# A change to a kernel

A Trainium2 kernel in raw Bass. Each change is traced through the code before it is run; then its result is given, and at the end why.

## The inputs

From the reference program:

~~~python
kernel_name = 'mk_xattn_ffn_d2_seqx_r8_2e4a65'
~~~

The reference program's inputs, by name, type and shape:

~~~text
x: float32 [16, 128, 128]
ctx_768: float32 [16, 128, 96]
L0_xattn_wq: float32 [128, 128]
L0_xattn_bq: float32 [128]
L0_xattn_wk: float32 [96, 128]
L0_xattn_bk: float32 [128]
L0_xattn_wv: float32 [96, 128]
L0_xattn_bv: float32 [128]
L0_xattn_wo: float32 [128, 128]
L0_xattn_bo: float32 [128]
L0_ffn_gate_w: float32 [8, 128]
L0_ffn_We: float32 [8, 128, 128]
L1_xattn_Wq: float32 [128, 1024]
L1_xattn_Wk: float32 [96, 1024]
L1_xattn_Wv: float32 [96, 1024]
L1_xattn_Wo: float32 [1024, 128]
L1_xattn_bo: float32 [128]
L1_xattn_q_down: float32 [128, 32]
L1_xattn_q_up: float32 [32, 1024]
L1_xattn_q_alpha: float32 [1]
L1_xattn_k_down: float32 [96, 32]
L1_xattn_k_up: float32 [32, 1024]
L1_xattn_k_alpha: float32 [1]
L1_xattn_v_down: float32 [96, 32]
L1_xattn_v_up: float32 [32, 1024]
L1_xattn_v_alpha: float32 [1]
L1_xattn_o_down: float32 [1024, 32]
L1_xattn_o_up: float32 [32, 128]
L1_xattn_o_alpha: float32 [1]
L1_xattn_Wk_ipa: float32 [96, 1024]
L1_xattn_Wv_ipa: float32 [96, 1024]
L1_ffn_router_w1: float32 [128, 128]
L1_ffn_router_w2: float32 [128, 16]
L1_ffn_w1: float32 [16, 128, 256]
L1_ffn_w2: float32 [16, 128, 256]
L1_ffn_w3: float32 [16, 256, 128]
~~~

## The kernel

This version passes the check below. Parts that the changes do not touch are left out, as marked.

~~~python
from contextlib import ExitStack
import concourse.bass as bass
from concourse import mybir
F32 = mybir.dt.float32
BF16 = mybir.dt.bfloat16
I32 = mybir.dt.int32
ALU = mybir.AluOpType
ACT = mybir.ActivationFunctionType
X = mybir.AxisListType.X
B, S, D = 16, 128, 128
C = 96
H = 16
# ... lines 13 to 29 left out
def after(eng, sem, value):
    if not isinstance(value, int) or value >= 1:
        eng.wait_ge(sem, value)
def there(b):
    return not isinstance(b, int) or 0 <= b < B
def there_expert(e):
    return not isinstance(e, int) or e < E1
def build_program(nc, T, out):
    with ExitStack() as ctx:
# ... lines 39 to 42 left out
        banks = ctx.enter_context(nc.psum_tensor("bank", [128, 8, BANK], F32))
        bank = [banks[:, n, :] for n in range(8)]
# ... lines 45 to 59 left out
        class Arena:
# ... lines 61 to 63 left out
            def again(self, first=0, end=None):
                self.at, self.end = first, end or self.size
            def take(self, shape, dt=F32):
# ... lines 67 to 71 left out
                assert self.at + words <= self.end, (self.at + words, self.end)
# ... lines 73 to 81 left out
        xT = sb("xT", [128, 2, 128])
# ... lines 83 to 118 left out
        lg = work.take([128, 4, E0])
# ... lines 120 to 185 left out
        ew_last = [work.take([128, words]) for e in range(4)]
        ohw_1 = work.take([128, 8, 2, 128])
        eo_1 = work.take([128, 4, 2, D])
        ctx_flat = ctx_all[:, :, :].rearrange("p b c -> p (b c)")
        ew_all = ew_first + [ctx_flat[:, words * e:words * e + words] for e in range(2)] + ew_early + ew_last
        xT4s = (xT4_early, xT4)
        xn_half, xgT = (xn_0, xn_1), (xgT_0, xgT_1)
        probs = sb("probs", [128, 2, 128])
        ex_max = sb("ex_max", [128, 2, 1])
        ex_sum = sb("ex_sum", [128, 2, 1])
        top = sb("top", [128, 2, CAP])
        top_at = sb("top_at", [128, 2, CAP], mybir.dt.uint32)
        top_at_f = sb("top_at_f", [128, 2, CAP])
        slot = sb("slot", [128, 2, 2, 2, E1])
        tok_i = sb("tok_i", [128, 1], I32)
        tok = sb("tok", [128, 1])
        e_mask = sb("e_mask", [128, E1])
        b_mask = sb("b_mask", [128, HB])
        b_pick = sb("b_pick", [128, HB], BF16)
        block = ctx.enter_context(nc.Block())
        made = named(sem, "made", "ext consts vm ident hmask masks cols bias_w bias_p bias")
        got = named(sem, "got", "x0 x1 x2 x3 ctx0 ctx1 ctx2 ctx3 qkv0 attn0 ffn0 attn1 route ew_first ew_ctx ew_early ew_last")
        x_in, ctx_in = (got.x0, got.x1, got.x2, got.x3), (got.ctx0, got.ctx1, got.ctx2, got.ctx3)
        ln = named(sem, "ln", "stats mv veps rstd")
        A = named(sem, "a", "ctx_tr cT xn xb tr xT qkv q_sb q_bf k_sb vm km qm smax maxed negT negT_sb "
                            "score exp pv rsum o proj x_new stats")
        F = named(sem, "f", "gate_tr gateT lower xn tr xT logit step ex ya yb ys0 ys1 sum x_new stats")
        W = named(sem, "w", "turned downT alpha ctx made taken added")
        Z = named(sem, "z", "xn xb tr xT q q_sb k0 k1 k0_sb k1_sb ki v v_sb vi0 vi1 score ipa_max maxed ipa_exp ipa_step ipa_p "
                            "exp sum rsum norm turned p_sb p_odd o o_sb proj x_new stats")
        R = named(sem, "r", "wide count tok picks xn tr xT hid th h logit max ex step topx top turned slot")
        G = named(sem, "g", "told oh got xg")
        X1 = named(sem, "x", "gv tanh a h eo eo_sb ohw")
        Y = named(sem, "y", "part sum x_new stored")
        def down_rows(n):
            return slice(0, RANK) if n == 0 else slice(C, C + RANK)
        FOLD_BANK = (0, 4, 5, 6, 0, 4, 0, 1, 2, 3, 0)
        KEYS_TAKEN, VALUES_TAKEN, IPA_K_TAKEN, ALL_TAKEN = 2, 4, 5, 7
        QUERIES_ADDED, ALL_ADDED = 2, 4
        HEAD_STEPS = 12
        FILL = 2
        LAST_TURNS = B - 2
        SPARE = 13
        def spare(b):
            return FILL <= b < SPARE
        def negmax_to(b):
            return TURN0[:, 128:256] if spare(b) else OUT0[:, 256:384]
        def project_to(b):
            return TURN0[:, 0:128] if spare(b) else OUT0[:, 384:512]
        def p_copied(t, n):
            done = CH * min(t, LAST_TURNS) + 2 * max(t - LAST_TURNS, 0) + n + 1
            if t < LAST_TURNS:
# ... lines 238 to 244 stand in the diff
        def dve_residual(dve, Z, t, add):
            dve.tensor_tensor(x_all[:, t, :], add, x_all[:, t, :], ALU.add).then_inc(Z.x_new, 1)
            dve.wait_ge(Z.x_new, t + 1)
        def dve_stats(dve, Z, t):
            dve.bn_stats(stats[:, t, :], x_all[:, t, :]).then_inc(Z.stats, 1)
        def own_blocks(c):
            at = CH * 128 * (c % 5)
            wide = vm_flat[:, at:at + CH * (128 + D0)].rearrange("p (g n) -> p g n", g=CH)
            return wide[:, :, 0:128].rearrange("p g (i n) -> p g i n", i=4)[:, :, :, 0:D0]
        def rw2_of(b):
            return rw2_wide[:, 128 * (b % 8):128 * (b % 8) + 128]
        def up_weights(e, n, c):
            return ew_all[e % E1][:, F1 * n + 128 * c:F1 * n + 128 * c + 128]
        def down_weights(e, c):
            return ew_all[e % E1][:, 2 * F1 + D * c:2 * F1 + D * c + D]
        def weights_of(e):
            return (got.ew_first, 4) if e < 4 else (got.ew_ctx, 2) if e < 6 else (got.ew_early, 6) if e < 12 else (got.ew_last, 4)
        def eo_of(e):
            return eo_0[:, e, :, :] if e < E1 else eo_1[:, e % 4, :, :]
        def ohw_of(e):
            return ohw_0[:, e, :, :] if e < E1 else ohw_1[:, e % 8, :, :]
        def halves(b_):
            return b_[:, :].rearrange("p (n t) -> p n t", n=2)
        FIRST_GATHERED = (7, 6, 7, 6, 0, 1, 2, 3)
        def told_in(b):
            return FIRST_GATHERED[b] if b < HB else b % 2
        def got_in(b):
            return FIRST_GATHERED[b] if b < HB else 2 + b % 2
        @block.sync
        def _(sp):
            for n in range(4):
                part = slice(4 * n, 4 * n + 4)
                sp.dma_start(x_all[:, part, :], T["x"][part, :, :].rearrange("b s d -> s b d")).then_inc(x_in[n], 16)
                sp.dma_start(ctx_all[:, part, :], T["ctx_768"][part, :, :].rearrange("b s c -> s b c")).then_inc(ctx_in[n], 16)
            for w, rows, name in ((wq1, D, "Wq"), (wk1, C, "Wk"), (wv1, C, "Wv")):
                sp.dma_start(w[0:rows, :], T["L1_xattn_" + name]).then_inc(got.attn1, 16)
            sp.dma_start(wo1[:, :, :], T["L1_xattn_Wo"].rearrange("(c p) n -> p c n", p=128)).then_inc(got.attn1, 16)
            sp.dma_start(bias1[:, :], T["L1_xattn_bo"].rearrange("(a n) -> a n", a=1).broadcast_to((128, D))).then_inc(got.attn1, 16)
            for n, name in enumerate("qkvo"):
                sp.dma_start(alpha[:, n:n + 1], T[f"L1_xattn_{name}_alpha"].rearrange("(a n) -> a n", a=1)
                             .broadcast_to((128, 1))).then_inc(got.attn1, 16)
            for n, (name, rows) in enumerate((("q", D), ("k", C), ("v", C))):
                sp.dma_start(down[0:rows, n, :], T[f"L1_xattn_{name}_down"]).then_inc(got.attn1, 16)
                sp.dma_start((up_q[:, :], wk1[C:C + RANK, :], wv1[C:C + RANK, :])[n], T[f"L1_xattn_{name}_up"])\
                    .then_inc(got.attn1, 16)
            sp.dma_start(down_o[:, :, :], T["L1_xattn_o_down"].rearrange("(c p) r -> p c r", p=128)).then_inc(got.attn1, 16)
            sp.dma_start(up_o[:, :], T["L1_xattn_o_up"]).then_inc(got.attn1, 16)
            sp.dma_start(wki[:, :], T["L1_xattn_Wk_ipa"]).then_inc(got.attn1, 16)
            sp.dma_start(wvi[:, :], T["L1_xattn_Wv_ipa"]).then_inc(got.attn1, 16)
            sp.dma_start(we[:, :, :], T["L0_ffn_We"].rearrange("e d m -> d e m")).then_inc(got.ffn0, 16)
            sp.wait_ge(A.x_new, B)
            sp.dma_start(rw1[:, :], T["L1_ffn_router_w1"]).then_inc(got.route, 16)
            sp.dma_start(rw2[:, :], T["L1_ffn_router_w2"]).then_inc(got.route, 16)
            def expert_weights(first, end):
                for e in range(first, end):
# ... lines 300 to 323 left out
        def _(pool):
# ... lines 325 to 336 left out
            pool.tensor_copy(ext[:, :, :], ident[:, 0:C].unsqueeze(1).broadcast_to((128, 2, C))).then_inc(made.ext, 1)
            pows = 0
            def rstds(first, end):
# ... lines 340 to 342 left out
                pool.tensor_tensor(rstd[:, first:end, 0], veps[:, first:end], minus_half[:, first:end], ALU.pow)\
# ... lines 344 to 356 left out
            own_rows = own_row[:, :].unsqueeze(2).broadcast_to(wide0)
            pool.wait_ge(made.masks, 1)
            pool.wait_ge(made.cols, 2 * CH)
            def round0(b):
# ... lines 361 to 368 left out
                if there(c):
                    pool.wait_ge(A.k_sb, c + 1)
                    after(pool, A.smax, 2 * (c - 2))
                    pool.tensor_tensor(km0[:, c % 3, :, :], k0T[:, c % 4, :].unsqueeze(1).broadcast_to(wide0), own_rows,
# ... lines 373 to 375 left out
                    pool.tensor_tensor(qm0[:, c % 4, :, :], q0T[:, c % 2, :].unsqueeze(1).broadcast_to(wide0), own_rows,
# ... lines 377 to 397 left out
            def norm(b, n):
                pool.wait_ge(Z.rsum, CH * b + n + 1)
                part = p1[:, b % 2, n, :, 0:ORG]
                pool.tensor_tensor(part, part, rsum1[:, b % 2, CH * n:CH * n + CH].unsqueeze(2).broadcast_to((128, CH, ORG)),
# ... lines 402 to 415 left out
            def tables():
# ... lines 417 to 425 left out
                pool.tensor_scalar(rw2_wide[:, :].rearrange("p (b n) -> p b n", b=8)[:, :, 0:E1],
                                   rw2[:, :].unsqueeze(1).broadcast_to((D, 8, E1)), 0.5, None, ALU.mult).then_inc(R.wide, 1)
# ... lines 428 to 460 left out
        def _(dve):
            means, powers = 0, 0
            def variances(stats_done, count, first, end):
                nonlocal means, powers
                dve.wait_ge(stats_done, count)
                for b in range(first, end):
                    dve.bn_aggr(mv[:, b, :], stats[:, b, :]).then_inc(ln.mv, 1)
                means += end - first
                dve.wait_ge(ln.mv, means)
                dve.tensor_scalar(veps[:, first:end], mv[:, first:end, 1], EPS, None, ALU.add).then_inc(ln.veps, 1)
                powers += 1
                return powers
            def first_statistics(first, end, loaded):
                dve.wait_ge(loaded, 16)
                for b in range(first, end):
                    dve_stats(dve, ln, b)
                return variances(ln.stats, end, first, end)
# ... lines 478 to 486 left out
            dve.tensor_copy(pick0[:, :, :], first_row[:, :].unsqueeze(2).broadcast_to((128, CH, 128))).then_inc(made.masks, 1)
# ... lines 488 to 492 left out
            def product_input():
                dve.wait_ge(got.qkv0, 16 * 6)
                dve.tensor_copy(bv0_wide[:, :], bv0[:, :].broadcast_to((128, 128))).then_inc(made.bias_w, 1)
# ... lines 496 to 503 left out
            def normalize(to, first, end, rstds_done, done):
                dve.wait_ge(ln.rstd, rstds_done)
                for b in range(first, end):
# ... lines 507 to 509 left out
                dve.wait_ge(A.smax, 2 * m + pair + 1)
                after(dve, A.negT, m - 1)
                to = negmax0[:, m % 2, :].rearrange("p (i r) -> p i r", i=4)[:, 2 * pair:2 * pair + 2, 0:CH]
                dve.tensor_reduce(to, MAX0.rearrange("p i (g n) -> p i g n", g=CH), X, ALU.max, negate=True)\
                    .then_inc(A.maxed, 1)
            def turned0(n):
                dve.wait_ge(A.negT, n + 1)
                dve.tensor_copy(negmax0T[:, n % 2, :], negmax_to(n - 1)).then_inc(A.negT_sb, 1)
            def residual0(y):
                dve.wait_ge(A.proj, y + 1)
                dve.wait_ge(A.xb, y + 1)
                dve.tensor_tensor(x_all[:, y, :], project_to(y + 2), x_all[:, y, :], ALU.add).then_inc(A.x_new, 1)
            def round0(b):
                n, m, t, y = b + 1, b + 2, b - 1, b - 2
                if -3 <= b <= -1:
                    rstd_at["first", b] = first_statistics(4 * (b + 4), 4 * (b + 5), x_in[b + 4])
                if b < FILL:
                    if there(y):
                        dve.wait_ge(A.proj, y + 1)
                    if there(n):
                        turned0(n)
                    if there(y):
                        residual0(y)
                    if there(m):
                        maxima0(m, 0)
                else:
                    if there(m):
                        maxima0(m, 0)
                    if there(n):
                        dve.wait_ge(A.negT, n + 1)
                    if there(y):
                        residual0(y)
                    if there(n):
                        turned0(n)
                    if there(m):
                        maxima0(m, 1)
                if there(y):
                    dve.wait_ge(A.x_new, y + 1)
                    dve_stats(dve, A, y)
                if b <= -2 or b % 4 == 3 and b < 8:
                    dve.wait_ge(ln.rstd, rstd_at["first", (b + 1) // 4 - 3] if b > -2 else 1)
                if there(b + 5):
                    xn0_of(b + 5)
                if b < FILL and there(m):
                    maxima0(m, 1)
                if there(t):
                    dve.wait_ge(A.pv, t + 1)
                    dve.reciprocal(rsum0[:, t % 2, :], OUT0[:, 128:256]).then_inc(A.rsum, 1)
                    dve.wait_ge(A.rsum, t + 1)
                    dve.tensor_tensor(o0T[:, t % 2, :], OUT0[:, 0:128], rsum0[:, t % 2, :], ALU.mult).then_inc(A.o, 1)
            steps = 0
            def step(ins):
                nonlocal steps
# ... lines 563 to 572 stand in the diff
            each, pairs = (128, 4, E0), (128, 4, E0, E0)
            def head_logits(j, got_l):
                dve.wait_ge(F.logit, j + 1)
# ... lines 576 to 590 stand in the diff
                step(dve.reciprocal(wsum[:, :], wsum[:, :]))
# ... lines 592 to 597 stand in the diff
                after(dve, F.x_new, g - 1)
                dve.tensor_tensor(ys[:, g % 2, half:E0, :], blocks(got_y),
                                  ffn_w[:, g % 8, half:E0].unsqueeze(2).broadcast_to((128, half, D)), ALU.mult)\
                    .then_inc(F.ys1, 1)
            def ffn_statistics(g):
                dve.wait_ge(F.x_new, g + 1)
                dve_stats(dve, F, g)
                rstd_at["batch", g] = variances(F.stats, g + 1, g, g + 1)
            def xn1_of(b):
                dve.wait_ge(ln.rstd, rstd_at["batch", b])
                after(dve, Z.tr, b - 1)
                dve_xn(dve, Z, b, b % 2)
            def added(s, n):
                to = (wq1[:, 512 * n:512 * n + 512], wo1[:, 4 * n:4 * n + 4, :].rearrange("p c n -> p (c n)"))[s >= 9]
                dve.wait_ge(W.made, s + 1)
                dve.tensor_tensor(to, bank[FOLD_BANK[s]][:, :], to, ALU.add).then_inc(W.added, 1)
            def shifted(b, n):
                got_s = blocks(bank[n])
                part = slice(CH * n, CH * n + CH)
                dve.wait_ge(Z.score, CH * b + n + 1)
                dve.tensor_reduce(ipa_max[:, b % 2, part], got_s[:, :, ORG:S], X, ALU.max).then_inc(Z.ipa_max, 1)
                dve.tensor_reduce(negmax1[:, b % 2, part], got_s[:, :, 0:ORG], X, ALU.max, negate=True)
                dve.wait_ge(Z.ipa_max, CH * b + n + 1)
                dve.tensor_tensor(ipa_s[:, b % 2, part, :], got_s[:, :, ORG:S],
                                  ipa_max[:, b % 2, part].unsqueeze(2).broadcast_to((128, CH, IPA)), ALU.subtract).then_inc(Z.maxed, 1)
            def turned(t, n):
                if t >= LAST_TURNS and n % 2 == 1:
                    return
                dve.wait_ge(Z.turned, CH * t + n + 1)
                dve.tensor_copy(p1T[:, CH * n:CH * n + CH, :], blocks(bank[(4, 6, 5, 4)[n]])).then_inc(Z.p_sb, 1)
            def summed(b, n):
                dve.wait_ge(Z.exp, CH * b + n + 1)
                part = slice(CH * n, CH * n + CH)
                dve.tensor_reduce(sums1[:, b % 2, part], p1[:, b % 2, n, :, 0:ORG], X, ALU.add).then_inc(Z.sum, 1)
                dve.wait_ge(Z.sum, CH * b + n + 1)
                dve.reciprocal(rsum1[:, b % 2, part], sums1[:, b % 2, part]).then_inc(Z.rsum, 1)
            def ipa_norm(b):
                dve.wait_ge(Z.ipa_exp, b + 1)
                dve.tensor_reduce(ipa_sum[:, b % 2, :], ipa_s[:, b % 2, :, :], X, ALU.add).then_inc(Z.ipa_step, 1)
                dve.wait_ge(Z.ipa_step, b * 2 + 1)
                dve.reciprocal(ipa_sum[:, b % 2, :], ipa_sum[:, b % 2, :]).then_inc(Z.ipa_step, 1)
                dve.wait_ge(Z.ipa_step, b * 2 + 2)
                dve.tensor_tensor(p1[:, b % 2, :, :, ORG:S].rearrange("p n c j -> p (n c) j"), ipa_s[:, b % 2, :, :],
                                  ipa_sum[:, b % 2, :].unsqueeze(2).broadcast_to((128, H, IPA)), ALU.mult)\
                    .then_inc(Z.ipa_p, 1)
            def picks():
                dve.tensor_reduce(e_mask[:, :], ident[:, :].rearrange("p (b e) -> p e b", b=HB), X, ALU.add).then_inc(R.picks, 1)
                dve.tensor_reduce(b_mask[:, :], ident[:, :].rearrange("p (b e) -> p b e", b=HB), X, ALU.add).then_inc(R.picks, 1)
                dve.wait_ge(R.picks, 2)
                dve.tensor_copy(b_pick[:, :], b_mask[:, :]).then_inc(R.picks, 1)
            def hidden(g):
                got_h = blocks(bank[7 if g < 2 else 2 * (g - 2)])
                dve.wait_ge(R.th, g + 1)
# ... lines 651 to 660 left out
                dve.tensor_reduce(ex_max[:, h, :], got_l[:, 0:128], X, ALU.max, negate=True).then_inc(R.max, 1)
            def probabilities(h):
                dve.wait_ge(R.ex, h + 1)
                routing(dve.tensor_reduce(ex_sum[:, h, :], probs[:, h, :], X, ALU.add))
                routing(dve.reciprocal(ex_sum[:, h, :], ex_sum[:, h, :]))
                routing(dve.tensor_scalar(probs[:, h, :], probs[:, h, :], ex_sum[:, h, :], None, ALU.mult))
            def eight(h, n):
                part = slice(8 * n, 8 * n + 8)
                routing(dve.max(top[:, h, part], probs[:, h, :]))
                routing(dve.max_index(top_at[:, h, part], top[:, h, part], probs[:, h, :]))
                if n < CAP // 8 - 1:
                    routing(dve.match_replace(probs[:, h, :], top[:, h, part], probs[:, h, :], -1.0))
            def places(h):
                wide = (128, E1, CAP)
                routing(dve.tensor_copy(top_at_f[:, h, :], top_at[:, h, :]))
                dve.wait_ge(R.picks, 3)
                after(dve, G.told, HB * h)
                dve.tensor_tensor(topx[:, :, :], top_at_f[:, h, :].unsqueeze(1).broadcast_to(wide),
                                  e_mask[:, :].unsqueeze(2).broadcast_to(wide), ALU.mult).then_inc(R.topx, 1)
            def slot_weights(h):
                routing(dve.tensor_reduce(ex_sum[:, h, :], top[:, h, :], X, ALU.add))
                routing(dve.tensor_scalar(ex_sum[:, h, :], ex_sum[:, h, :], 1e-9, None, ALU.add))
                routing(dve.reciprocal(ex_sum[:, h, :], ex_sum[:, h, :]))
                dve.tensor_scalar(top[:, h, :], top[:, h, :], ex_sum[:, h, :], None, ALU.mult).then_inc(R.top, 1)
            def slots_taken(h):
                dve.wait_ge(R.turned, h + 1)
                dve.tensor_copy(slot[:, h, :, :, :].rearrange("p w k e -> p (w k e)"), bank[1 - h][:, 0:4 * E1]).then_inc(R.slot, 1)
            def onehot(b):
                dve.wait_ge(G.told, b + 1)
                after(dve, G.got, b - 1)
                if b == 0:
                    dve.wait_ge(R.tok, 2)
                dve.tensor_scalar(oh[:, b % 2, :, :].rearrange("p e s -> p (e s)"), bank[told_in(b)][:, :], tok[:, :], None,
                                  ALU.is_equal).then_inc(G.oh, 1)
            def round1(b):
                f, t, g = b + 1, b - 1, b + 4
                if there(b):
                    shifted(b, 0)
                if there(t):
                    turned(t, 0)
                if b == B:
                    onehot(5)
                if there(b):
                    shifted(b, 1)
                if there(t):
                    turned(t, 1)
                if b == 15:
                    onehot(0)
                if there(b):
                    summed(b, 0)
                if head_of(b):
                    head_logits(head_of(b), bank[7])
                if b == 13:
# ... lines 714 to 721 stand in the diff
                    hidden(0)
                if there(t):
                    turned(t, 2)
                if b == 15:
                    onehot(1)
                if b == B:
                    onehot(6)
                if there(b):
                    shifted(b, 3)
                if there(f):
                    dve.wait_ge(Z.k0, f + 1)
                    dve.tensor_copy(k1T[:, f % 2, 0:4, 0:ORG], bank[6][:, 0:4 * ORG].rearrange("p (c n) -> p c n", c=4))\
                        .then_inc(Z.k0_sb, 1)
                if there(t):
                    turned(t, 3)
                if b == 13:
                    probabilities_max(0, bank[7])
                if b == 14:
                    eight(0, 2)
                if b == 15:
                    onehot(2)
                if b == B:
                    onehot(7)
                if there(g):
                    weighted(g, bank[7])
                if there(b):
                    summed(b, 1)
                if b == 15:
                    onehot(3)
                if there(b):
# ... lines 752 to 759 stand in the diff
                    picks()
                if b == 13:
                    probabilities(0)
                    eight(0, 0)
                if b == 14:
                    eight(0, 3)
                    places(0)
                if b == 15:
                    onehot(4)
                if b == B:
                    normalize(xn_half[1], HB, 12, rstd_at["half", 1], R.xn)
                    normalize(xn_half[1], 12, B - 1, rstd_at["half", 2], R.xn)
                if there(t):
                    dve.wait_ge(Z.proj, t + 1)
                    dve.wait_ge(Z.xb, t + 1)
                    dve_residual(dve, Z, t, bank[7][:, 0:D])
                    dve_stats(dve, Z, t)
                if b == 9:
                    rstd_at["half", 0] = variances(Z.stats, HB, 0, HB)
                if b in (10, 11):
                    normalize(xn_half[0], 4 * (b - 10), 4 * (b - 9), rstd_at["half", 0], R.xn)
                if b == 13:
                    rstd_at["half", 1] = variances(Z.stats, 12, HB, 12)
                if b == 14:
# ... lines 784 to 791 stand in the diff
                    added(9, 0)
                    added(10, 1)
            for b in range(-4, B + 2):
                if b == 14:
                    head_logits(0, bank[0])
                round0(b)
                if b == -4:
                    product_input()
                if b == -3:
                    products_taken()
                if b in (5, 9, 13, 17):
                    rest = variances(A.stats, b - 1, b - 5, b - 1) if b < 17 else None
                    rstd_at["group", (b - 5) // 4] = rest
                if b == 12:
                    head_input(0)
                if b == 14:
                    head_weights(0)
                if b >= 15:
                    weighted(b - 15, bank[3])
                if b == 16:
                    head_input(1)
                if b == 17:
                    added(4, 0)
                    added(5, 1)
                if b >= 16:
                    ffn_statistics(b - 16)
                    xn1_of(b - 16)
            rstd_at["group", 3] = variances(A.stats, B, B - 4, B)
            for b in range(-1, B + 1):
                round1(b)
            rest = variances(Z.stats, B, B - 1, B)
            def gated(e, c):
                got_gv = halves(bank[4 + c])
                dve.wait_ge(X1.tanh, 2 * e + c + 1)
                dve.scalar_tensor_tensor(a_all[:, c, :], tanhs[:, c, :], 1.0, got_gv[:, 0, :], ALU.add, ALU.mult).then_inc(X1.a, 1)
                dve.wait_ge(X1.a, 2 * e + c + 1)
                after(dve, X1.eo, e - 1)
                dve.tensor_tensor(hs[:, e % 2, c, :], a_all[:, c, :], got_gv[:, 1, :], ALU.mult).then_inc(X1.h, 1)
            def residual(h, k):
                dve.wait_ge(Y.sum, h + 1)
                part = x_all[:, HB * h + 4 * k:HB * h + 4 * k + 4, :]
                dve.tensor_tensor(part, banks[:, 0:4, 128 * k:128 * k + 128], part, ALU.add).then_inc(Y.x_new, 1)
            for e in range(2 * E1):
                gated(e, 0)
                if e == 0:
                    normalize(xn_half[1], B - 1, B, rest, R.xn)
                gated(e, 1)
                if e == 0:
                    slots_taken(0)
                if e in (2, 3):
                    hidden(e)
                if e == 4:
                    probabilities_max(1, bank[3])
# ... lines 845 to 863 left out
        def _(act):
# ... lines 865 to 870 left out
            act.dma_start(bias0[:, :], T["L0_xattn_bo"].rearrange("(a n) -> a n", a=1).broadcast_to((128, D))).then_inc(got.attn0, 16)
            act.preload_act_table(ACT.Exp)
            act.wait_ge(made.vm, 1)
            def round0(b):
# ... lines 875 to 882 left out
                if there(a):
                    act.wait_ge(A.tr, a + 1)
                    act.activation(xT[:, a % 2, :], TURN0[:, 0:128], ACT.Copy).then_inc(A.xT, 1)
# ... lines 886 to 900 left out
            def head_turned(j, got_x):
                act.wait_ge(F.tr, j + 1)
                after(act, F.yb, 4 * (j - 1))
                act.activation(xT0[:, 4 * (j % 2):4 * (j % 2) + 4, :], blocks(got_x), ACT.Copy).then_inc(F.xT, 1)
# ... lines 905 to 923 left out
                        .then_inc(W.downT, 1)
            def down_o_turned(n):
                act.wait_ge(W.turned, 2 + n)
                act.activation(downT[:, 1 + 4 * n:5 + 4 * n, :], blocks(bank[5 + n], RANK), ACT.Copy,
                               scale=alpha[0:RANK, 3:4]).then_inc(W.downT, 1)
            def take(s):
                act.wait_ge(W.made, s + 1)
                got_w = bank[FOLD_BANK[s]]
                if s < 4:
                    w, n = (wk1, wv1)[s // 2], s % 2
                    to, got_w = w[0:C, 512 * n:512 * n + 512], got_w[0:C, :]
                elif s == 6:
                    to, got_w = ipa_kT[:, :, :, :], got_w[:, :].rearrange("p (c b j) -> p c b j", c=8, b=B)
                else:
                    to, got_w = ipa_v[:, 512 * (s - 7):512 * (s - 7) + 512], got_w[0:B * IPA, :]
                act.activation(to, got_w, ACT.Copy).then_inc(W.taken, 1)
            def powers(b, n):
                act.wait_ge(Z.maxed, CH * b + n + 1)
                for c in range(CH):
                    ins = act.activation(p1[:, b % 2, n, c, 0:ORG], blocks(bank[n])[:, c, 0:ORG], ACT.Exp,
                                         bias=negmax1[:, b % 2, CH * n + c:CH * n + c + 1])
                ins.then_inc(Z.exp, 1)
            def queries(f, n):
                act.wait_ge(Z.q, 2 * f + n + 1)
                act.activation(q1T[:, f % 2, 4 * n:4 * n + 4, :], blocks(bank[5 - n]), ACT.Copy,
                               scale=D1 ** -0.5).then_inc(Z.q_sb, 1)
            def outputs(t, n):
                act.wait_ge(Z.o, 2 * t + n + 1)
                act.activation(o1T[:, 4 * n:4 * n + 4, :], blocks(bank[5 - n]), ACT.Copy).then_inc(Z.o_sb, 1)
            def values(f, n):
                act.wait_ge(Z.v, 2 * f + n + 1)
                act.activation(v1[0:ORG, f % 2, 512 * n:512 * n + 512], bank[5 + n][0:ORG, :], ACT.Copy).then_inc(Z.v_sb, 1)
            def turned(t, n):
                act.wait_ge(Z.turned, CH * t + n + 1)
                act.activation(p1T[:, CH * n:CH * n + CH, :], blocks(bank[(4, 6, 5, 4)[n]]), ACT.Copy).then_inc(Z.p_odd, 1)
            def inputs(b):
                act.wait_ge(Z.tr, b + 1)
                act.activation(xT[:, b % 2, :], bank[7][:, 0:128], ACT.Copy).then_inc(Z.xT, 1)
            def route_turned(g):
                act.wait_ge(R.tr, g + 1)
                after(act, R.hid, g - 1)
                act.activation(xT4s[g % 2][:, :, :], blocks(bank[7 if g < 2 else 2 * (g - 2)]), ACT.Copy).then_inc(R.xT, 1)
            def route_tanh(g):
                act.wait_ge(R.hid, g + 1)
                after(act, R.h, g)
                act.activation(tanhs4[:, :, :], blocks(bank[7 if g < 2 else 2 * (g - 2)]), ACT.Tanh, scale=0.5).then_inc(R.th, 1)
            def route_powers(h, got_l):
                act.wait_ge(R.max, h + 1)
                act.activation(probs[:, h, :], got_l[:, 0:128], ACT.Exp, bias=ex_max[:, h, :]).then_inc(R.ex, 1)
            def gathered(b):
                act.wait_ge(G.got, b + 1)
                act.activation(xgT[b // HB][:, b % HB, :, :], bank[got_in(b)][:, :].rearrange("p (e s) -> p e s", e=E1), ACT.Copy)\
# ... lines 976 to 985 stand in the diff
                    route_tanh(1)
                if there(f):
                    queries(f, 0)
                if there(b):
                    powers(b, 1)
                if b == 15:
                    turned(t, 1)
                if there(f):
                    queries(f, 1)
                if b == 12:
                    route_tanh(0)
                if there(g):
                    weighted(g, bank[7])
                if there(b):
                    powers(b, 2)
                if b == 15:
                    gathered(0)
                if there(b):
                    powers(b, 3)
                if b == 15:
                    turned(t, 3)
                    gathered(1)
                if b == B:
                    gathered(4)
                    turned(t, 1)
                    gathered(5)
                    turned(t, 3)
                if there(b):
                    act.activation(ipa_s[:, b % 2, :, :], ipa_s[:, b % 2, :, :], ACT.Exp).then_inc(Z.ipa_exp, 1)
                if head_of(b):
                    head_powers(head_of(b))
                if there(t):
                    outputs(t, 0)
                if b == 12:
                    route_turned(1)
                if b == 13:
                    route_powers(0, bank[7])
                if b == 15:
                    gathered(2)
                if b == B:
                    gathered(6)
                if b == -1:
                    take(6)
                if there(f):
                    act.wait_ge(Z.k1, f + 1)
                    act.activation(k1T[:, f % 2, 4:8, 0:ORG], bank[6][:, 0:4 * ORG].rearrange("p (c n) -> p c n", c=4), ACT.Copy)\
                        .then_inc(Z.k1_sb, 1)
                if b == -1:
                    take(7)
                    take(8)
                if there(t):
                    outputs(t, 1)
# ... lines 1038 to 1096 left out
        def _(pe):
# ... lines 1098 to 1146 left out
            def round0(b):
# ... lines 1148 to 1150 left out
                after(pe, A.xT, min(a, B))
# ... lines 1152 to 1158 left out
                if there(c):
                    pe.wait_ge(A.xT, c + 1)
                    pe.wait_ge(A.cT, c // 4 + 1)
                    pe.matmul(TURN0[:, 256:384], wk0[:, :], cT_all[:, c, :], start=True, stop=True)
                    pe.matmul(TURN0[:, 128:256], wq0[:, :], xT[:, c % 2, :], start=True, stop=True)
# ... lines 1164 to 1174 left out
                else:
# ... lines 1176 to 1180 left out
                    if spare(b):
                        pe.wait_ge(A.xT, min(a + 1, B))
# ... lines 1183 to 1196 left out
            def head_logits(j, to):
                pe.wait_ge(F.xT, j + 1)
# ... lines 1199 to 1252 left out
            def queries(f, n, freed, count):
                pe.wait_ge(Z.xT, f + 1)
                after(pe, freed, count)
                for c in range(4):
                    part = slice(512 * n + 128 * c, 512 * n + 128 * c + 128)
                    mm = pe.matmul(blocks(bank[5 - n])[:, c, :], wq1[:, part], xT[:, f % 2, :], start=True, stop=True)
# ... lines 1259 to 1274 left out
                        mm = pe.matmul(blocks(bank[5 - n])[D1 * odd:D1 * odd + D1, c, :], v1[:, t % 2, D1 * h:D1 * h + D1],
                                       p1T[:, CH * (2 * n + odd) + c, :], start=True, stop=True)
                mm.then_inc(Z.o, 1)
            def values(f, n, freed, count):
                after(pe, freed, count)
                pe.matmul(bank[5 + n][0:ORG, :], cT_all[:, f, 0:ORG], wv1[0:C, 512 * n:512 * n + 512], start=True, stop=True)\
                    .then_inc(Z.v, 1)
            def inputs(b):
                pe.wait_ge(Z.xn, b + 1)
                pe.transpose(bank[7][:, 0:128], xn[:, b % 2, :], ident[:, :]).then_inc(Z.tr, 1)
            def route_turn(g, to):
                pe.wait_ge(R.xn, 4 * g + 4)
                for k in range(4):
                    mm = pe.transpose(blocks(to)[:, k, :], xn_half[g // 2][:, 4 * (g % 2) + k, :], ident[:, :])
                mm.then_inc(R.tr, 1)
            def route_hidden(g, to):
                pe.wait_ge(R.xT, g + 1)
                pe.matmul(to[:, :], rw1[:, :], xT4s[g % 2][:, :, :], start=True, stop=True).then_inc(R.hid, 1)
            def route_logits(h, to):
                pe.wait_ge(R.h, 2 * h + 2)
                pe.wait_ge(R.wide, 2)
                for b in range(HB):
                    mm = pe.matmul(to[:, 0:128], rw2_of(b), hT4[:, b // 4, b % 4, :], start=(b == 0), stop=(b == HB - 1))
                mm.then_inc(R.logit, 1)
            by_row = ident[:, :].rearrange("p (k n e) -> p n k e", k=2, n=4)
            def turn_slots(h, to):
                pe.wait_ge(R.top, h + 1)
                for w, what in enumerate((top_at_f, top)):
                    for n in range(4):
                        mm = pe.matmul(to[32 * n:32 * n + 32, 2 * E1 * w:2 * E1 * w + 2 * E1], what[:, h, :], by_row[:, n, :, :],
                                       start=True, stop=True)
                mm.then_inc(R.turned, 1)
            def tell(b, freed, count):
                pe.wait_ge(R.topx, b // HB + 1)
                after(pe, freed, count)
                pe.matmul(bank[told_in(b)][:, :], b_pick[:, b % HB:b % HB + 1].broadcast_to((128, 128)),
                          topx[:, :, :].rearrange("p e s -> p (e s)"), start=True, stop=True).then_inc(G.told, 1)
            def gather(b):
                pe.wait_ge(G.oh, b + 1)
                if b >= HB:
                    after(pe, G.xg, b - 1)
                pe.matmul(bank[got_in(b)][:, :], xn_half[b // HB][:, b % HB, :], oh[:, b % 2, :, :].rearrange("p e s -> p (e s)"),
                          start=True, stop=True).then_inc(G.got, 1)
            def round1(b):
                f, t, g, j = b + 1, b - 1, b + 4, head_of(b)
                if b == 0:
                    pe.wait_ge(W.taken, ALL_TAKEN)
                    pe.wait_ge(W.added, ALL_ADDED)
                if there(b):
                    scores(b, 0)
                if there(t):
                    turn(t, 0, Z.o_sb, 2 * t)
                if b == B:
                    gather(4)
                after(pe, Z.x_new, t)
                if j:
                    head_turn(j, bank[7])
                if b == 12:
                    route_turn(0, bank[7])
                if b == 13:
                    route_hidden(1, bank[7])
                if b == 15:
                    tell(0, Z.x_new, t)
                if there(f):
                    queries(f, 0, Z.v_sb, 2 * f - 1)
                if there(t):
                    if b == B:
                        pe.wait_ge(G.xg, 4)
                    turn(t, 1, Z.v_sb, 2 * min(f, B))
                if b == B:
                    tell(6, Z.exp, CH * 15 + 3)
                    tell(7, Z.exp, CH * 15 + 4)
                if j:
                    head_logits(j, bank[7])
                if there(f):
                    queries(f, 1, *((Z.p_sb, CH * t + 1) if there(t) else (Z.q_sb, 2 * f)))
                if b == 12:
                    route_hidden(0, bank[7])
                if there(g):
                    if j:
                        pe.wait_ge(F.step, HEAD_STEPS * j + 1)
                    ffn(g, 0, bank[7])
                if there(b):
                    scores(b, 1)
                if there(t):
                    turn(t, 2, *((Z.q_sb, 2 * f + 1) if there(f) else (Z.v_sb, 2 * B - 1)))
                if b == B:
                    gather(5)
                if b == 15:
                    gather(0)
                    tell(1, *p_copied(t, 1))
                if there(f):
                    keys(f, 0, *((Z.p_sb, CH * t + 2) if there(t) else (Z.v_sb, 2 * f)))
                if b == -1:
                    pe.wait_ge(W.added, QUERIES_ADDED)
                    fold(6)
                if there(t):
                    turn(t, 3, *((Z.q_sb, 2 * f + 2) if there(f) else p_copied(t, 0)))
                if b == 13:
                    route_logits(0, bank[7])
                if b == 15:
                    gather(1)
                    tell(2, G.xg, 1)
                if there(g):
                    pe.wait_ge(F.ys0, g + 1)
                    ffn(g, 1, bank[7])
                if there(t):
                    outputs(t, 0, *p_copied(t, 2))
                if b == 12:
                    pe.wait_ge(R.h, 1)
                    route_turn(1, bank[7])
                if b == 15:
# ... lines 1387 to 1405 left out
                if b == 12:
                    pe.wait_ge(R.xT, 2)
# ... lines 1408 to 1418 left out
                if there(t):
                    pe.wait_ge(Z.o_sb, 2 * t + 2)
                    after(pe, Z.xT, min(b + 3, B))
# ... lines 1422 to 1475 left out
            pe.wait_ge(Z.xT, 1)
# ... lines 1477 to 1501 left out
            def combine(e, k, first, last):
                for n in range(4):
                    rows = slice(32 * n, 32 * n + 32)
                    mm = pe.matmul(bank[n][:, 128 * k:128 * k + 128], ohw_of(e)[rows, k, :], eo_of(e)[rows, k, :],
                                   start=first, stop=last)
                return mm
            def part(first, end):
                pe.wait_ge(X1.eo_sb, end)
                pe.wait_ge(X1.ohw, end)
                after(pe, Y.x_new, 2)
                for e in range(first, end):
                    for k in range(2):
                        mm = combine(e, k, e == E1 and k == 0, e == 2 * E1 - 1 and k == 1)
                mm.then_inc(Y.sum if end == 2 * E1 else Y.part, 1)
# ... lines 1516 to 1571 left out
~~~

## The check

Each version is built for the chip and then run in the instruction-level simulator with its race detector on. The run must end, and the outputs must be finite and agree with the reference within bounds. A version can fail by a data race, a semaphore race, a deadlock, NaN or inf, wrong values, a read of memory that it has not written, or a refusal by the build. The simulator fills memory that was never written with NaN and refuses most reads of bytes that still belong to an earlier tile. The race detector takes semaphore waits and drains, with what follows from them, as order. Queue order serves between TensorE's matmuls and transposes, except in the row-tile case below; on another engine it does not order a compute instruction's write after an earlier compute instruction's read, whatever the distance. It also counts as data races, when nothing orders them, two engines on one PSUM bank and 32-partition quadrant, reads included; two matmuls from different row tiles of one tiling mode into one bank and quadrant; and two Pool instructions in which different Q7 cores both read or both write the same 16 partitions, the cores being counted from each operand's start partition. A wait on an engine's compute instruction covers its earlier compute instructions. Most reads of SBUF or PSUM bytes last written under another tensor's name are refused, padding included.

## Change 1, to the kernel above

~~~diff
--- before.py
+++ after.py
@@ -238,7 +238,7 @@
                 return Z.p_sb, done
             return (Z.p_odd, 2 * (t - LAST_TURNS) + n // 2 + 1) if n % 2 else (Z.p_sb, done - n // 2)
         def head_of(b):
-            return (b + 5) // 4 if (b + 5) % 4 == 0 and b <= 7 else None
+            return {-1: 1, 1: 2, 5: 3}.get(b)
         def dve_xn(dve, Z, b, u):
             dve.tensor_scalar(xn[:, u, :], x_all[:, b, :], mv[:, b, 0:1], rstd[:, b, :],
                               ALU.subtract, ALU.mult).then_inc(Z.xn, 1)
@@ -563,10 +563,10 @@
                 steps += 1
                 ins.then_inc(F.step, 1)
                 dve.wait_ge(F.step, steps)
-            def head_input(j):
+            def head_input(j, first=0, end=4):
                 dve.wait_ge(ln.rstd, rstd_at["group", j])
                 after(dve, F.tr, j)
-                for k in range(4):
+                for k in range(first, end):
                     b = 4 * j + k
                     dve.tensor_scalar(xn0[:, k, :], x_all[:, b, :], mv[:, b, 0:1], rstd[:, b, :],
                                       ALU.subtract, ALU.mult).then_inc(F.xn, 1)
@@ -576,15 +576,17 @@
                 step(dve.tensor_copy(lg[:, :, :], got_l[:, 0:4 * E0].rearrange("p (b e) -> p b e", b=4)))
                 step(dve.tensor_reduce(top0[:, :], lg[:, :, :], X, ALU.max))
                 step(dve.tensor_tensor(ew[:, :, :], lg[:, :, :], top0[:, :].unsqueeze(2).broadcast_to(each), ALU.subtract))
-            def head_weights(j):
-                mine = lg[:, :, :].unsqueeze(3).broadcast_to(pairs)
-                other = lg[:, :, :].unsqueeze(2).broadcast_to(pairs)
+            mine = lg[:, :, :].unsqueeze(3).broadcast_to(pairs)
+            other = lg[:, :, :].unsqueeze(2).broadcast_to(pairs)
+            def head_ties():
                 step(dve.tensor_tensor(tie[:, :, :, :], other, mine, ALU.is_ge))
                 step(dve.tensor_tensor(tie[:, :, :, :], tie[:, :, :, :], lower[:, :, :].unsqueeze(1).broadcast_to(pairs),
                                        ALU.mult))
+            def head_beats():
                 step(dve.tensor_tensor(beat[:, :, :, :], other, mine, ALU.is_gt))
                 step(dve.tensor_tensor(beat[:, :, :, :], beat[:, :, :, :], tie[:, :, :, :], ALU.max))
                 step(dve.tensor_reduce(nbeat[:, :, :], beat[:, :, :, :], X, ALU.add))
+            def head_shares(j):
                 dve.wait_ge(F.ex, j + 1)
                 step(dve.scalar_tensor_tensor(ew[:, :, :], nbeat[:, :, :], 1.5, ew[:, :, :], ALU.is_lt, ALU.mult))
                 step(dve.tensor_reduce(wsum[:, :], ew[:, :, :], X, ALU.add))
@@ -592,6 +594,10 @@
                 to = ffn_w[:, 4 * (j % 2):4 * (j % 2) + 4, :]
                 after(dve, F.ys0, 4 * (j - 1))
                 step(dve.tensor_tensor(to, ew[:, :, :], wsum[:, :].unsqueeze(2).broadcast_to(each), ALU.mult))
+            def head_weights(j):
+                head_ties()
+                head_beats()
+                head_shares(j)
             def weighted(g, got_y):
                 half = E0 // 2
                 dve.wait_ge(F.yb, g + 1)
@@ -714,8 +720,14 @@
                     hidden(1)
                 if b == 14:
                     eight(0, 1)
+                if b in (4, 8):
+                    head_shares((b + 4) // 4)
                 if there(b + 3) and b >= 0:
                     ffn_statistics(b + 3)
+                if b in (2, 6):
+                    head_ties()
+                if b in (3, 7):
+                    head_beats()
                 if there(b):
                     shifted(b, 2)
                 if b == 12:
@@ -752,8 +764,8 @@
                     summed(b, 2)
                     summed(b, 3)
                     ipa_norm(b)
-                if head_of(b):
-                    head_weights(head_of(b))
+                if b == -1:
+                    head_weights(1)
                 if there(b + 3) and b < 0:
                     ffn_statistics(b + 3)
                 if b == 9:
@@ -784,8 +796,10 @@
                     slot_weights(0)
                 if b == 15:
                     rstd_at["half", 2] = variances(Z.stats, B - 1, 12, B - 1)
-                if b in (2, 6):
-                    head_input((b + 6) // 4)
+                if b in (-1, 3):
+                    head_input((b + 9) // 4, 0, 2)
+                if b in (0, 4):
+                    head_input((b + 8) // 4, 2, 4)
                 if there(b + 3):
                     xn1_of(b + 3)
                 if b == -1:
@@ -976,10 +990,10 @@
                     .then_inc(G.xg, 1)
             def round1(b):
                 f, t, g = b + 1, b - 1, b + 4
-                if there(b):
-                    powers(b, 0)
                 if head_of(b):
                     head_turned(head_of(b), bank[7])
+                if there(b):
+                    powers(b, 0)
                 if b == 12:
                     route_turned(0)
                 if b == 13:
~~~

### Trace

**Step 1. Hunks in order.**
- `head_of`: the rounds of heads 1, 2, 3 go from -1, 3, 7 to -1, 1, 5. It drives PE `head_turn`/`head_logits` (bank 7), ACT `head_turned`/`head_powers` and DVE `head_logits`.
- `head_input(j, first, end)`: part of `xn0`, semaphore `F.xn`.
- `head_weights` is split into `head_ties`, `head_beats` and `head_shares`. The views `mine` and `other` are hoisted.
- A wrapper `head_weights(j)` calls all three.
- DVE `round1`: shares at b = 4, 8; ties at 2, 6; beats at 3, 7.
- DVE `round1`: the full `head_weights(1)` only at b = -1.
- DVE `round1`: `head_input` halves at b = -1, 0 and 3, 4, where whole ones stood at 2 and 6.
- ACT `round1`: `head_turned` now precedes `powers(b, 0)`.

**Step 2. Do the F.step numbers still match HEAD_STEPS = 12?**
Logits give 3 steps, ties 2, beats 3. Shares give 4: product, reduce, reciprocal and the `ffn_w` write. The sum is 12. Heads 0 and 1 finish at 24. Head 2 makes 25-27 at b=1, 28-29 at b=2, 30-32 at b=3 and 33-36 at b=4. Head 3 makes 37-39 at b=5 and ends at 48 at b=8. PE waits `HEAD_STEPS * j + 1`, which is 25 at b=1 and 37 at b=5, and each is the copy of its own logits. `step` waits after every increment, so no count is met by another head's work.

**Step 3. Is a head buffer overwritten while its value is carried over rounds?**
`lg` of head 2 is written at b=1 and read at 2 and 3. The next write is at b=5. `tie` goes from 2 to 3, `nbeat` from 3 to 4, `ew` from 1 to 4. `head_shares` waits `F.ex, j + 1` for ACT's exponential, issued in round 1 or 5. Each DVE read is followed by `dve.wait_ge(F.step, steps)`, so the later write is ordered. The arena lines that place these buffers and the expert-weight DMA waits are left out; the last use moves from b=7 to b=8, and no printed line reuses them there.

**Step 4. Are the weights ready when used?**
Token g = b+4 first needs head 2 at b=4, g=8. DVE runs `head_shares(2)` before `weighted(8)`. Head 3 is needed at b=8, g=12, and its shares are in that round too. ACT's wait in `weighted` is left out. Its increments come from DVE work that needs only `powers(b, 0)` and `powers(b, 1)`, at most, both queued before ACT's `weighted`, so no cycle appears. The slot guard `after(dve, F.ys0, 4 * (j - 1))` is 4 for j=2 (g=3 was at b=-1) and 8 for j=3 (g=7 was at b=3). Both are met earlier.

**Step 5. Are head_input's indices and sources right?**
At b=-1, (8)//4 = 2 with k = 0, 1; at b=0, 8//4 = 2 with k = 2, 3. At b=3, 12//4 = 3; at b=4, 12//4 = 3. All four tiles of head 2 exist before PE round 1, and those of head 3 before round 5. `rstd_at["group", 2]` is set at round0 b=13 and `["group", 3]` after that loop. The guard `after(dve, F.tr, j)` for j=2 needs `head_turn(1)`, which PE issues early in round -1. For j=3 it needs `head_turn(2)`, from round 1. The statistics and x of tokens 8 to 11 are next replaced by the later FFN work: `ffn_statistics(8)` is at b=5.

**Step 6. Is xT0 free?**
`after(act, F.yb, 4 * (j - 1))` asks 4 at b=1 (token 3, round -1) and 8 at b=5 (token 7, round 3). The half used by group 1 is not the one head 2 writes. That closes it, without a cycle: PE issues those products in earlier rounds.

**Step 7. Who empties bank 7 before the moved head_turn?**
PE at the start of a round runs `scores(b, 0)`, `turn(t, 0, Z.o_sb, 2 * t)`, `after(pe, Z.x_new, t)` and then `head_turn(j, bank[7])`. Formerly the first heads with a real attention predecessor were at b=3 and 7: the wait was `Z.x_new >= 2` or 6. That residual follows a projection, and the projection is guarded by `after(pe, Z.xT, min(b + 3, B))`, so ACT's `inputs` copy out of bank 7 was also finished.

Now b=1 gives t=0. `after` with value 0 emits no wait at all. What last used bank 7? The guard `min(b + 3, B)` before the projection shows that `inputs(b + 2)` is transposed in round b. In round 0 this is `inputs(2)`: PE writes `bank[7][:, 0:128]`, and ACT reads it with `act.activation(xT[:, b % 2, :], bank[7][:, 0:128], ACT.Copy).then_inc(Z.xT, 1)`, making Z.xT 3. The projection guard in round 0 stands under `if there(t)`, and t=-1, so it is skipped.

The unchanged protection in round 1 was `queries(f, 0, ...)` with f=2: `pe.wait_ge(Z.xT, f + 1)`, a wait for 3, before `ffn(5, 0, bank[7])`. The new `head_turn(2)` stands before that wait.

**Step 8. Does another wait order the copy?**
ACT's printed part of `round1` runs down to `outputs(t, 1)` without an `inputs` call, so the copy is later, in the omitted tail. PE's earlier dependences on round 0 can be the query and key copies and the exponentials, all before that point on ACT. `turn(0, 0)` gets `Z.o_sb, 0`, no wait. Its probabilities come through DVE sums and Pool `norm`, which rest on `Z.exp` and `Z.ipa_exp`, also earlier. The needed `F.xn` = 12 comes from DVE's `head_input(2, 2, 4)` in round 0; DVE waits there on nothing ACT does after its copy of `inputs(2)`. In round 1 the `Z.v_sb` waits for 3 and 4 lie in `queries` and `turn(t, 1)`, behind `head_turn`. The bodies of `scores`, `turn` and `head_turn` are left out; no printed wait reaches Z.xT 3.

So the PE transpose into bank 7 and ACT's read of bank 7 are unordered. Queue order on PE orders its own two writes, not the other engine's read. The Trainium skill's page "PSUM — Partial Sum Buffer" says a TensorE write and a ScalarE read of one bank and quadrant must be kept apart by a semaphore, whatever the columns. Here even the columns overlap.

**Step 9. Rounds -1 and 5, and the ACT swap.**
At b=-1 head 1 is where it was. At b=5, `Z.x_new >= 4` covers the projection of token 3 and through it the `inputs` copy; no fault there. The ACT swap only puts `head_turned` before `powers(b, 0)`: PE needs no `powers(b, 0)` result before `head_turn`, so it cannot block.

**Step 10. Weighing.**
Step counts, carried buffers, slots and indices hold. One fault stands out: in round 1, `after(pe, Z.x_new, 0)` is empty and `head_turn(2, bank[7])` overtakes the `Z.xT >= 3` wait. The forecast is a data race on bank 7 between PE and ACT, with the remaining doubt in the omitted bodies.

Verdict before the run: it fails with a data race (chance of passing: 22 in 100).

### Result

The version failed with a data race.

~~~text
PsumBankConflict: PSUM bank conflict (core 0): PE WRITE(bank) and the earlier Activation READ(bank) both use PSUM bank 7, partitions 0-31, and nothing orders them: the earlier instruction is Activation instruction #190 and engine PE is only synchronized with Activation instructions through #189.
Prior Instruction I-3327 : ACT Activation wait:S[z_tr]>=3 out=[dt.float32@xT_set:[[256, 128], [1, 128]]] in=[dt.float32@bank_set+3584:[[4096, 128], [1, 128]], 0, 1, 0] func=ActivationFunctionType.Copy  update:S[z_xT]++1
Current Instruction I-5874 :  PE Matmult wait:S[f_xn]>=12 out=[dt.float32@bank_set+3584:[[4096, 128], [1, 128]]] in=[dt.float32@ident_set:[[128, 128], [1, 128]], dt.float32@work_set+13352:[[42032, 128], [1, 128]]] start_tensor_calc=True stop_tensor_calc=True is_transpose=True tile_size=(128, 128) tile_position=(0, 0) 
~~~

## Trying a fix

Steps 7 and 8 found this fault. I-3327 is ACT's `inputs(2)`, which waits z_tr >= 3 and raises z_xT to 3; I-5874 is the `head_turn` transpose, which waits only f_xn >= 12. A repair must put `Z.xT >= f + 1` before `head_turn(j, bank[7])`.

~~~diff
--- before.py
+++ after.py
@@ -1343,4 +1343,5 @@
                 after(pe, Z.x_new, t)
                 if j:
+                    pe.wait_ge(Z.xT, f + 1)
                     head_turn(j, bank[7])
                 if b == 12:
~~~

At b=1 the wait is for 3, exactly the copy in the message; at -1 and 5 it asks 1 and 7. `queries(f, 0, ...)` asks the same counts shortly afterwards, and ACT makes these copies before it reaches `head_turned`, so no cycle should appear. DVE's earlier bank 7 reads are covered by `F.xn`. The remaining risk is a hidden fault in left-out lines, such as an expert-weight DMA over head buffers now used until b=8. Chance of passing: 80 in 100.

The patched version passed the check.

The run confirms that the added wait orders the pair in the message and that no second fault shows; the patched version was not run on a chip. The patch cures the fault and keeps the whole change. Only b = 1 needs the wait: at b = 5, `Z.x_new` >= 4 already covers token 3's projection, which was issued after a wait for `Z.xT` >= 7. So "A repair must put `Z.xT >= f + 1`" is too strict: any wait that orders the copy of `inputs(2)` before `head_turn(2, bank[7])` would serve. That ACT "makes these copies before it reaches `head_turned`" rests on left-out lines, since no call of `inputs` on ACT is printed.

## Why change 1 failed

The rule that decides the case comes from the message and from the Trainium skill's page "PSUM — Partial Sum Buffer": two engines on one bank and quadrant need a semaphore between them.

In the first kernel head 2 ran at b = 3. There `Z.x_new` >= 2 covered token 1's projection, itself issued after `after(pe, Z.xT, min(b + 3, B))` had asked for 5, the count of round 2's copy.

On a chip. Nothing there orders the two either: an overlap raises `PSUM_COLLISION` and can corrupt the read, and an early write replaces the input.

The trace in hindsight. The forecast was right. Steps 7 and 8 decided it and hold: the empty wait at t = 0, the projection guard skipped at t = -1, and the count of 3 awaited only in `queries`. Step 8 rested on the left-out bodies of `scores`, `turn` and `head_turn`, and on the omitted place of ACT's `inputs` call; the result settles that nothing there orders the pair. The arena placement in step 3 and ACT's `weighted` wait in step 4 were also left out. The patched version keeps the same schedule and passes, so under this check those doubts close as well.

To carry over. When a PSUM write moves to an earlier round, compute every guard before it with that round's index, including a helper that drops waits below 1, and check that a wait that covers another engine's last access to that bank and quadrant still stands before the write.
